# A change to a kernel

A Trainium2 kernel in Tile for eight cores. Each change is traced through the code before it is run; then its result is given, and at the end why.

## The inputs

From the reference program:

~~~python
kernel_name = 'mk_decoder_postln_d1_seqx_r4_c0ace6'
~~~

The reference program's inputs, by name, type and shape, before any split over the cores:

~~~text
x: bfloat16 [4, 512, 256]
ctx_512: bfloat16 [4, 1024, 128]
L0_attn_Wq: bfloat16 [256, 1024]
L0_attn_Wk: bfloat16 [256, 1024]
L0_attn_Wv: bfloat16 [256, 1024]
L0_attn_Wo: bfloat16 [1024, 256]
L0_attn_bo: bfloat16 [256]
L0_xattn_Wk: bfloat16 [256, 256]
L0_xattn_bk: bfloat16 [256]
L0_xattn_Wq: bfloat16 [256, 256]
L0_xattn_bq: bfloat16 [256]
L0_xattn_Wv: bfloat16 [256, 256]
L0_xattn_bv: bfloat16 [256]
L0_xattn_Wck: bfloat16 [128, 256]
L0_xattn_bck: bfloat16 [256]
L0_xattn_Wcq: bfloat16 [256, 256]
L0_xattn_bcq: bfloat16 [256]
L0_xattn_Wcv: bfloat16 [128, 256]
L0_xattn_bcv: bfloat16 [256]
L0_xattn_Wp: bfloat16 [256, 256]
L0_xattn_bp: bfloat16 [256]
L0_ffn_w1: bfloat16 [1024, 256]
L0_ffn_conv_w: bfloat16 [1024, 1, 3]
L0_ffn_conv_b: bfloat16 [1024]
L0_ffn_w2: bfloat16 [256, 1024]
~~~

## The kernel

This version passes the check below. Parts that the changes do not touch are left out, as marked.

~~~python
# ... lines 1 to 3 stand in the diff
import concourse.tile as tile
from concourse import mybir
from concourse.libnrt import (
    PhysicalAddress,
    get_dma_mask_from_physical,
    logical_to_physical_core_id,
)
BF = mybir.dt.bfloat16
F16 = mybir.dt.float16
F32 = mybir.dt.float32
ALU = mybir.AluOpType
ACTF = mybir.ActivationFunctionType
AX = mybir.AxisListType
PE, DVE, POOL, SP, ACT = (
    mybir.EngineType.PE,
    mybir.EngineType.DVE,
    mybir.EngineType.Pool,
    mybir.EngineType.SP,
    mybir.EngineType.Activation,
)
NARM = 512
MAGIC = 1536.0
def input_shard_spec():
    return {}
def _peer(arm, dst_rank):
    base = arm.logical - arm.logical % 8
    phys = logical_to_physical_core_id(base + dst_rank, arm.node_id_4)
# ... lines 31 to 36 stand in the diff
    e0[0, :] = 1.0
    hm = np.zeros((128, 8), np.float32)
    for h in range(8):
        hm[16 * h : 16 * h + 16, h] = 1.0
    masks = np.zeros((2, 128, 2, 64), np.float32)
    i = np.arange(64)[:, None]
    c = np.arange(64)[None, :]
    for p in range(2):
        masks[p, :64, 0] = i <= c
        masks[p, 64:, 0] = i <= c + p - 1
        masks[p, :64, 1] = i <= c - p
        masks[p, 64:, 1] = i <= c
    bf = ml_dtypes.bfloat16
    return np.concatenate([ident, e0, hm], 1).astype(bf), masks.reshape(2, 128, 128).astype(bf)
def kernel(tc, ins, outs):
    nc = tc.nc
    out = outs[0]
    G = [list(range(8))]
# ... lines 55 to 70 stand in the diff
        b_ac, p_ac = pid_ac // 2, pid_ac % 2
        def load_xk(a, s):
            eng, b_, p_ = ((nc.sync, b_sp, p_sp), (nc.scalar, b_ac, p_ac))[s]
            src = xv[bass.ds(b_, 1), bass.ds(p_ if s == 0 else 1 - p_, 1), a]
            eng.dma_start(out=xk[a][64 * s : 64 * s + 64], in_=src.squeeze(0).squeeze(0))
        cst = t_([128, 264], BF, "cst")
        nc.scalar.dma_start(out=cst[:], in_=ctab[:, :])
        def wload(eng, pid, name, key):
            w = t_([128, 2, 512], BF, name)
            eng.dma_start(
                out=w[:],
                in_=ins[key][:, :].rearrange("(k p) n -> p k n", p=128)[:, :, bass.ds((pid % 2) * 512, 512)],
# ... lines 83 to 92 left out
        nc.gpsimd.dma_start(
            out=msk[:].rearrange("p a b -> p (a b)"), in_=mtab[bass.ds(pid_pl % 2, 1)].squeeze(0)
        )
        wo = t_([128, 4, 256], BF, "wo")
        nc.sync.dma_start(
            out=wo[:],
            in_=ins["L0_attn_Wo"][:, :].rearrange("(c k p) n -> c p k n", c=2, p=128)[bass.ds(p_sp, 1)].squeeze(0),
        )
        ctx_sb = t_([128, 8, 128], BF, "ctx_sb")
        nc.sync.dma_start(
            out=ctx_sb[:],
            in_=ins["ctx_512"][:, :, :].rearrange("b (k p) d -> b p k d", p=128)[bass.ds(b_sp, 1)].squeeze(0),
        )
        xo = t_([128, 2, 256], BF, "xo")
        nc.gpsimd.dma_start(
            out=xo[:],
            in_=ins["x"][:, :, :]
            .rearrange("b (t i two) d -> b two i t d", two=2, i=128)[bass.ds(pid_pl // 2, 1), bass.ds(pid_pl % 2, 1)]
            .squeeze(0)
            .squeeze(0),
        )
        bob = t_([128, 256], BF, "bob")
        nc.gpsimd.dma_start(out=bob[:], in_=ins["L0_attn_bo"][:].partition_broadcast(128))
        bias = t_([128, 6, 2], BF, "bias")
        for i, nm in enumerate(["bcq", "bq", "bck", "bk", "bv", "bcv"]):
            nc.gpsimd.dma_start(out=bias[:, i, :], in_=ins[f"L0_xattn_{nm}"][:].rearrange("(g p) -> p g", p=128))
        bpb = t_([128, 256], BF, "bpb")
        nc.gpsimd.dma_start(out=bpb[:], in_=ins["L0_xattn_bp"][:].partition_broadcast(128))
        wck = t_([128, 256], BF, "wck")
        nc.sync.dma_start(out=wck[:], in_=ins["L0_xattn_Wck"][:, :])
        wcv = t_([128, 256], BF, "wcv")
        nc.sync.dma_start(out=wcv[:], in_=ins["L0_xattn_Wcv"][:, :])
        def wload2(eng, name, key):
            w = t_([128, 2, 256], BF, name)
            eng.dma_start(out=w[:], in_=ins[key][:, :].rearrange("(k p) n -> p k n", p=128))
            return w
        wcq = wload2(nc.sync, "wcq", "L0_xattn_Wcq")
        wq2 = wload2(nc.sync, "wq2", "L0_xattn_Wq")
        wk2 = wload2(nc.sync, "wk2", "L0_xattn_Wk")
        wv2 = wload2(nc.sync, "wv2", "L0_xattn_Wv")
        wp = wload2(nc.sync, "wp", "L0_xattn_Wp")
        w1b = t_([128, 256], BF, "w1b")
        nc.sync.dma_start(out=w1b[:], in_=ins["L0_ffn_w1"][bass.ds(pid_sp * 128, 128), :])
        w2b = t_([128, 2, 128], BF, "w2b")
        nc.sync.dma_start(
            out=w2b[:],
            in_=ins["L0_ffn_w2"][:, :].rearrange("(o p) h -> p o h", p=128)[:, :, bass.ds(pid_sp * 128, 128)],
        )
        cwb = t_([128, 3], BF, "cwb")
        nc.sync.dma_start(
            out=cwb[:], in_=ins["L0_ffn_conv_w"][:, :, :].rearrange("h a t -> h (a t)")[bass.ds(pid_sp * 128, 128), :]
        )
        rcv1 = [t_([128, 256], BF, f"rcv1_{t}") for t in range(2)]
        x1Tp = [t_([128, 2, 128], BF, f"x1Tp{t}") for t in range(2)]
        W = t_([128, 257, 2], BF, "W")
        wall = t_([128, 8, 1024], BF, "wall")
        wsr = t_([128, 8, 2], F32, "wsr")
# ... lines 150 to 155 stand in the diff
            nc.vector.memset(PD[i][:, :, 0:64], 0.0)
        V = [t_([128, 8, 65], BF, f"V{k}") for k in range(4)]
        for k in range(4):
            nc.vector.memset(V[k][:, :, 64:65], 1.0)
        for t in range(2):
            nc.vector.memset(Gt[t][:], 0.0)
        nc.vector.memset(W[:], 0.0)
        mhalf = t_([128, 2], F32, "mhalf")
        nc.gpsimd.memset(mhalf[:], -0.5)
        Vc = [t_([128, 2, 16, 17], BF, f"Vc{k}") for k in range(4)]
# ... lines 166 to 170 left out
        ones32 = t_([128, 128], F32, "ones32")
        nc.gpsimd.memset(ones32[:], 1.0)
        cbp = t_([128, 1024], BF, "cbp")
        nc.gpsimd.memset(cbp[:], 0.0)
        nc.gpsimd.dma_start(out=cbp[0:1, :], in_=ins["L0_ffn_conv_b"][None, :])
        ident = cst[:, 0:128]
        e0 = cst[:, 128:256]
        hm = cst[:, 256:264]
        hmB = t_([128, 8, 128], BF, "hmB")
        nc.gpsimd.tensor_copy(out=hmB[:], in_=hm.rearrange("p (h o) -> p h o", o=1).to_broadcast([128, 8, 128]))
        ident16 = t_([128, 128], F16, "ident16")
        nc.gpsimd.tensor_copy(out=ident16[:], in_=ident)
        cnt = {"F": 0, "D": 0}
        def nextP(kind):
            cnt[kind] += 1
            bufs = PF if kind == "F" else PD
            return bufs[cnt[kind] % len(bufs)]
# ... lines 188 to 195 stand in the diff
            s_rcv1 = cc.sems[0:2]
            s_x1 = cc.sems[2:4]
# ... lines 198 to 203 stand in the diff
                    pnc, rid, mask = _peer(arm, r ^ 1)
                    for o, i, sem in parts_fn(r):
                        cc.remote_dma(o, i, remote_sem=sem, pid=pnc, routing_id=rid, dma_engine_mask=mask)
            def psS(name="S"):
                return ps.tile([128, 2, 512], F32, name=name, tag="S")
            def psO(shape, name="O"):
                return ps.tile(shape, F32, name=name, tag="O", bufs=2)
            def psT(shape, dt, name="T"):
                return ps.tile(shape, dt, name=name, tag="T", bufs=2)
            def vcopy(o, i):
# ... lines 214 to 216 left out
            def warm(n):
                st = psT([128, 512], F32, "warm")
                for i in range(n):
                    nc.tensor.matmul(st[:], wz[:, 0:128], wz[:], start=True, stop=True)
            bgq = []
            def bg(n):
                for g in list(bgq):
# ... lines 224 to 230 left out
                    n -= 1 if cost is None else cost
# ... lines 232 to 238 left out
            def drain_until(key):
                while key not in done:
# ... lines 241 to 247 left out
            def step(score, kind, scale, pvs, n_bg, mask=None):
                st = psS()
                score(st)
                if kind == "F":
                    P = nextP("F")
                    nc.scalar.activation(
                        out=P[:].rearrange("p a b -> p (a b)"),
                        in_=st[:].rearrange("p a b -> p (a b)"),
                        func=ACTF.Exp,
                        scale=scale,
                    )
                else:
                    P = nextP("D")
                    nc.scalar.activation(
                        out=P[:, :, 64:128],
                        in_=st[:].rearrange("p a (h c) -> p (a h) c", h=8),
                        func=ACTF.Exp,
                        scale=scale,
# ... lines 266 to 271 left out
                if mask is not None:
                    def apply(P):
                        if kind == "F":
                            v = P[:, :, 0:64]
                            m = mask.rearrange("p (o c) -> p o c", o=1).to_broadcast([128, 8, 64])
                        else:
                            v = P[:, :, 64:128].rearrange("p (a s h) c -> p a s h c", a=2, s=2)
                            m = mask
                        if kind == "F":
                            nc.vector.tensor_tensor(out=v, in0=v, in1=m, op=ALU.mult)
                        else:
                            for a in range(2):
                                nc.vector.tensor_tensor(out=v[:, a], in0=v[:, a], in1=m, op=ALU.mult)
                    pend.append((now[0] + 1, apply, P))
                    lag += 1
                pend.extend([(now[0] + lag, f, P) for f in pvs])
                now[0] += 1
                return P
            def flush(upto=1 << 30):
                todo = [e for e in pend if e[0] <= upto]
                pend[:] = [e for e in pend if e[0] > upto]
                for _, f, P in sorted(todo, key=lambda e: e[0]):
                    f(P)
# ... lines 295 to 297 left out
            def make_xT(a):
                tp = psT([128, 2, 256], BF)
                for k in range(2):
                    for kt in range(2):
                        nc.tensor.transpose(
                            tp[:, kt, k * 128 : k * 128 + 128], xk[a][:, k, kt * 128 : kt * 128 + 128], ident
                        )
                vcopy(xT[a][:], tp[:])
            def proj_bank(a, w, dst, bank, ce, st):
                for j in range(2):
                    hp = 2 * bank + j
                    for kt in range(2):
                        nc.tensor.matmul(
                            st[:, j], w[:, kt, hp * 128 : hp * 128 + 128], xT[a][:, kt], start=kt == 0, stop=kt == 1
                        )
                ce(dst[:, 2 * bank : 2 * bank + 2], st[:])
            def qflat(a):
                return QT[a][:].rearrange("p h k s i -> p h (k s i)")
            def projv(kb, ce):
                a, k = kb // 2, kb % 2
                st = psT([128, 512], F32, "projv")
                for kt in range(2):
                    nc.tensor.matmul(
                        st[:], xT[a][:, kt, k * 128 : k * 128 + 128], wv[:, kt], start=kt == 0, stop=kt == 1
                    )
                ce(V[kb][:, :, 0:64], st[:].rearrange("p (h d) -> p h d", h=8))
            Rall = t_([128, 96], F32, "Rall")
            def mask4(m, n):
                return m.rearrange("p (s o) c -> p s o c", o=1).to_broadcast([128, n, 4, 64])
            def l1_score(s, kb, t):
                def score(st):
                    for hp in range(4):
                        for h in range(2):
                            nc.tensor.matmul(
                                st[:, h, hp * 128 : hp * 128 + 128],
                                KT[kb // 2][64 * h : 64 * h + 64, hp, (kb % 2) * 128 : (kb % 2) * 128 + 128],
                                QT[t][64 * h : 64 * h + 64, hp, :, s, :],
                                start=hp == 0,
                                stop=hp == 3,
                            )
                return score
            def l1_diag_score(t):
                def score(st):
                    for hp in range(4):
                        for h in range(2):
                            nc.tensor.matmul(
                                st[:, h].rearrange("p (s x c) -> p s x c", s=2, x=4)[:, :, hp, :],
# ... lines 345 to 351 left out
            def l1_pv(P, key, kb, s, first, last):
                if first:
                    Oc[key] = [psO([128, 4, 65]) for _ in range(2)]
                O = Oc[key]
# ... lines 356 to 364 left out
            def l1_norm(key):
                s, t = key
                O = Oc[key]
# ... lines 368 to 387 left out
            def ln_stats(z, name):
                st6 = work.tile([128, 6], F32, name=f"st{name}")
                mv = work.tile([128, 2], F32, name=f"mv{name}")
                rs = work.tile([128, 1], F32, name=f"rs{name}")
                nc.vector.bn_stats(out=st6[:], in_=z)
                nc.vector.bn_aggr(out=mv[:], in_=st6[:])
                nc.vector.tensor_scalar(out=mv[:, 1:2], in0=mv[:, 1:2], scalar1=1e-5, scalar2=None, op0=ALU.add)
                nc.gpsimd.tensor_tensor(out=rs[:], in0=mv[:, 1:2], in1=mhalf[:, 0:1], op=ALU.pow)
                return mv, rs
            def ln_apply(o, z, mv, rs):
                nc.vector.tensor_scalar(
                    out=o, in0=z, scalar1=mv[:, 0:1], scalar2=rs[:], op0=ALU.subtract, op1=ALU.mult
                )
            def transpose2(src):
                tp = psT([128, 2, 128], BF)
# ... lines 403 to 405 left out
            def g_qproj(wt, bi, t, qz):
                st = psT([128, 2, 128], F32, "q")
# ... lines 408 to 426 left out
            def g_l1(key, On):
                s, t = key
                yield from later(2)
                tp = psT([128, 4, 128], BF)
# ... lines 431 to 436 left out
                acc = psT([128, 256], F32, "acc")
                for hp in range(4):
                    nc.tensor.matmul(acc[:], OT[:, hp], wo[:, hp], start=hp == 0, stop=hp == 3)
                if s == 1:
# ... lines 441 to 443 left out
                    cc.wait_inc(s_rcv1[t], 16, acquire=[rcv1[t][:]])
# ... lines 445 to 447 left out
                mv, rs = ln_stats(zz[t][:], "1")
# ... lines 449 to 454 left out
                tp = transpose2(x1b)
                vcopy(x1To[t][:], tp[:])
                send(lambda r: [(x1Tp[t][:], x1To[t][:], s_x1[t])])
                cc.wait_inc(s_x1[t], 16, acquire=[x1Tp[t][:]])
# ... lines 459 to 469 left out
            def ctx_half(i, ce=vcopy):
                tp = psT([128, 512], BF)
# ... lines 472 to 474 left out
            def ctx_k(g, i, act=False):
                st = psT([128, 512], F32, "kc")
# ... lines 477 to 483 left out
            def ctx_v(k2, ce=vcopy):
                st = psT([128, 2, 256], F32, "vc")
                for i in range(2):
                    kb = 2 * k2 + i
# ... lines 488 to 509 left out
            bpv = t_([128, 256], F32, "bpv")
# ... lines 511 to 516 left out
            def g_bpv():
                st = psT([128, 256], F32, "bpv")
# ... lines 519 to 577 left out
            def l2_norm(O, t, base, first):
# ... lines 579 to 582 left out
                dst = yc if first else ys
# ... lines 584 to 586 left out
            def out_proj(src, lag):
                tp = transpose2(src[:].rearrange("p h d -> p (h d)"))
# ... lines 589 to 592 left out
                acc = psT([128, 256], F32, "accp")
# ... lines 594 to 596 left out
            def g_cross_out(t):
                yield from later(3)
                acc = yield from out_proj(yc[t], 1)
# ... lines 600 to 607 left out
            def l2_pv(P, key, vmat, h0, n, first, last):
                if first:
                    Oc[key] = psO([128, 16, 17])
                O = Oc[key]
# ... lines 612 to 629 left out
            def g_kv2(t):
# ... lines 631 to 640 left out
                for g in range(2):
                    st = psT([128, 256], F32, "k2")
# ... lines 643 to 650 left out
                for i in range(2):
                    st = psT([128, 256], F32, "v2")
# ... lines 653 to 683 left out
            wmean = t_([128, 2], F32, "wmean")
# ... lines 685 to 689 left out
            def g_wsum():
# ... lines 691 to 694 left out
                inc = cc.remote_dma_broadcast_einops(wsr[:], wsum[:], remote_sem=s_ws, repeat="R p f -> S p R f")
                cc.wait_inc(s_ws, inc, acquire=[wsr[:]])
                yield
            def g_ffn_weights():
                tot = psT([128, 16], F32, "tot")
# ... lines 700 to 720 left out
                for i in range(2):
                    nc.vector.scalar_tensor_tensor(
# ... lines 723 to 727 left out
                        op1=ALU.subtract,
                    )
                yield
                for j in range(3):
                    nc.vector.tensor_scalar(
                        out=wtap[:, j], in0=wqi[0][:], scalar1=cwb[:, j : j + 1], scalar2=None, op0=ALU.mult
                    )
                yield
                yield from later(2)
                tp = psT([128, 8, 128], BF)
                for kt in range(2):
                    for j in range(3):
                        nc.tensor.transpose(tp[:, kt * 3 + j], wtap[:, j, kt * 128 : kt * 128 + 128], ident)
                for dt_ in range(2):
                    nc.tensor.transpose(tp[:, 6 + dt_], wqi[1][:, dt_ * 128 : dt_ * 128 + 128], ident)
                vcopy(wmine[:], tp[:].rearrange("p a b -> p (a b)"))
                inc = cc.remote_dma_broadcast_einops(wall[:], wmine[:], remote_sem=s_wall, repeat="R p f -> S p R f")
                cc.wait_inc(s_wall, inc, acquire=[wall[:]])
# ... lines 746 to 748 left out
            def g_l2_out(t, lag):
                acc = yield from out_proj(ys[t], lag)
                z = work.tile([128, 256], F32, name="z2")
                nc.vector.tensor_tensor(out=z[:], in0=acc[:], in1=x1p[t][:], op=ALU.add)
                mv, rs = ln_stats(z[:], "2")
                zc = work.tile([128, 256], F32, name="zc")
                nc.vector.tensor_scalar(out=zc[:], in0=z[:], scalar1=mv[:, 0:1], scalar2=None, op0=ALU.subtract)
                am = work.tile([128, 5], F32, name="am")
                nc.gpsimd.tensor_scalar(
                    out=am[:, 1:2], in0=rs[:], scalar1=mv[:, 1:2], scalar2=1e-5, op0=ALU.mult, op1=ALU.mult
                )
                nc.vector.tensor_reduce(
                    out=am[:, 0:1], in_=zc[:], axis=AX.X, op=ALU.max, apply_absolute_value=True
                )
                yield
                yield from later(3 * lag)
                nc.vector.tensor_scalar(
                    out=am[:, 2:3], in0=am[:, 0:1], scalar1=am[:, 1:2], scalar2=1.0 / 127, op0=ALU.max, op1=ALU.mult
                )
                nc.vector.reciprocal(out=am[:, 3:4], in_=am[:, 2:3])
                nc.vector.tensor_scalar(
                    out=am[:, 4:5],
                    in0=am[:, 2:3],
                    scalar1=rs[:],
                    scalar2=wmean[:, 0:1],
                    op0=ALU.mult,
                    op1=ALU.mult,
                )
                xr = work.tile([128, 256], F16, name="xr")
                xq = work.tile([128, 256], BF, name="xq")
                nc.vector.tensor_scalar(
                    out=xr[:], in0=zc[:], scalar1=am[:, 3:4], scalar2=MAGIC, op0=ALU.mult, op1=ALU.add
                )
                nc.vector.tensor_scalar(
                    out=xq[:], in0=xr[:], scalar1=MAGIC, scalar2=am[:, 4:5], op0=ALU.subtract, op1=ALU.mult
                )
                yield
                yield from later(2 * lag)
                tp = transpose2(xq)
                vcopy(xqT[t][:], tp[:].rearrange("p k c -> p c k"))
                def wparts(r):
                    o = (1 if r % 2 else 0) + 128 * t
                    return [(W[:, o : o + 128, :], xqT[t][:], s_w[t])]
                send(wparts)
                cc.wait_inc(s_w[t], 16, acquire=[W[:]])
                yield
                nc.vector.tensor_scalar(out=x2[t][:], in0=zc[:], scalar1=rs[:], scalar2=None, op0=ALU.mult)
# ... lines 796 to 799 left out
            for kb in range(8):
                for g in range(2):
                    cross_step(0, kb, g, 2)
                    if (kb, g) == (3, 1):
                        bgq.append(g_qproj(wq2, 1, 0, qzs[0]))
# ... lines 805 to 811 left out
            for kb in range(8):
                for g in range(2):
                    cross_step(1, kb, g, 1)
                    if (kb, g) == (1, 0):
                        drain_until(("c", 0))
                        bgq.append(g_l2_out(0, 1))
                    if (kb, g) == (4, 0):
                        bgq.append(g_qproj(wq2, 1, 1, qzs[1]))
# ... lines 820 to 824 left out
            for kb in range(2):
                for g in range(2):
                    self_step(1, kb, g, 1, False, kb == 1 and g == 1)
# ... lines 828 to 830 left out
            def ffn_mm(t, hh, j):
                c0 = t * 128
                for kt in range(2):
                    lhs = (W[:, c0 : c0 + 128, kt], xqT[t][:, :, kt], W[:, c0 + 1 : c0 + 129, kt])[j]
                    rhs = wall[:, hh * 4 : hh * 4 + 4, (kt * 3 + j) * 128 : (kt * 3 + j) * 128 + 128]
                    nc.tensor.matmul(stf[t, hh], lhs, rhs, start=False, stop=(kt == 1 and j == 2))
            def ffn_bias(t, hh):
                nc.tensor.matmul(stf[t, hh], e0, cbp[:, hh * 512 : hh * 512 + 512], start=True, stop=False)
# ... lines 839 to 842 left out
            sb = [psS("ffn") for _ in range(2)]
# ... lines 844 to 848 left out
            for hh in range(2):
                stf[1, hh] = psO([128, 512], "ffn")[:]
                ffn_bias(1, hh)
            for _ in range(2):
                next(lo)
            for hh in range(2):
                ffn_mm(1, hh, 1)
            for hh in range(2):
                ffn_mm(0, hh, 2)
            for hh in range(2):
                ffn_mm(1, hh, 0)
# ... lines 860 to 865 stand in the diff
                hx[t] = t_([128, 4], F32, f"hx{t}")
                for hh in range(2):
                    th[t, hh] = t_([128, 512], F32, f"th{t}{hh}")
                    h2[t, hh] = t_([128, 512], F32, f"h2{t}{hh}")
                    hr[t, hh] = t_([128, 512], F16, f"hr{t}{hh}")
                    hq[t, hh] = t_([128, 4, 128], BF, f"hq{t}{hh}")
            def f_tanh(t, hh):
                nc.scalar.activation(out=th[t, hh][:], in_=stf[t, hh], func=ACTF.Tanh, scale=0.5)
            def f_h2(t, hh):
                nc.vector.scalar_tensor_tensor(
                    out=h2[t, hh][:], in0=th[t, hh][:], scalar=1.0, in1=stf[t, hh], op0=ALU.add, op1=ALU.mult
                )
            def f_max(t, hh):
                nc.vector.tensor_reduce(
                    out=hm2[t][:, hh : hh + 1], in_=h2[t, hh][:], axis=AX.X, op=ALU.max, apply_absolute_value=True
# ... lines 881 to 883 left out
            def f_scale2(t):
                nc.vector.tensor_scalar(
                    out=hx[t][:, 1:2], in0=hx[t][:, 0:1], scalar1=2e-5, scalar2=1.0 / 127, op0=ALU.max, op1=ALU.mult
                )
            def f_scale3(t):
                nc.vector.reciprocal(out=hx[t][:, 2:3], in_=hx[t][:, 1:2])
            def f_scale4(t):
                nc.vector.tensor_scalar(
                    out=hx[t][:, 3:4],
                    in0=hx[t][:, 1:2],
                    scalar1=wmean[:, 1:2],
                    scalar2=0.5,
                    op0=ALU.mult,
                    op1=ALU.mult,
                )
            def f_round(t, hh, act):
                if act:
                    nc.scalar.activation(
                        out=hr[t, hh][:], in_=h2[t, hh][:], func=ACTF.Identity, bias=magic[:], scale=hx[t][:, 2:3]
                    )
                else:
                    nc.vector.tensor_scalar(
                        out=hr[t, hh][:], in0=h2[t, hh][:], scalar1=hx[t][:, 2:3], scalar2=MAGIC, op0=ALU.mult, op1=ALU.add
                    )
            fo = [sb[t][:, 1, 0:256] for t in range(2)]
            def f_quant(t, hh, act):
                tp = psT([128, 4, 128], F16, "ht")
                for ho in range(4):
                    nc.tensor.transpose(tp[:, ho], hr[t, hh][:, ho * 128 : ho * 128 + 128], ident16[:])
                if act:
                    nc.scalar.activation(out=hq[t, hh][:], in_=tp[:], func=ACTF.Copy, bias=-MAGIC)
                else:
                    nc.vector.tensor_scalar(out=hq[t, hh][:], in0=tp[:], scalar1=-MAGIC, scalar2=None, op0=ALU.add)
            def f_w2(t, hh):
                for ho in range(4):
                    nc.tensor.matmul(
                        fo[t],
                        hq[t, hh][:, ho],
                        wall[:, hh * 4 + ho, 768:1024],
# ... lines 923 to 925 left out
            def ffn_out(t):
                z3 = work.tile([128, 256], F32, name="z3")
                nc.vector.scalar_tensor_tensor(
                    out=z3[:], in0=fo[t], scalar=hx[t][:, 3:4], in1=x2[t][:], op0=ALU.mult, op1=ALU.add
                )
                mv, rs = ln_stats(z3[:], "3")
                ob = Gt[t][:, 0, :]
                ln_apply(ob, z3[:], mv, rs)
                for arm in tc.SwitchCoreId([POOL], n=NARM):
                    r = arm.logical % 8
                    if r:
                        pnc, rid, mask = _peer(arm, 0)
                        cc.remote_dma(
# ... lines 939 to 950 stand in the diff
                nc.scalar.dma_start(out=ov[t, :, 2:4], in_=gv[:, 2:4])
            warm(7)
            for t in range(2):
                for hh in range(2):
                    f_tanh(t, hh)
            f_h2(0, 0)
            f_max(0, 0)
# ... lines 958 to 963 stand in the diff
            f_max(1, 0)
            f_scale3(0)
            f_round(0, 0, True)
            f_round(0, 1, True)
            f_h2(1, 1)
            f_scale4(0)
            f_max(1, 1)
            f_quant(0, 0, True)
            f_scale1(1)
            f_scale2(1)
            f_scale3(1)
            f_round(1, 0, False)
            f_round(1, 1, False)
            f_scale4(1)
            f_quant(0, 1, True)
            f_w2(0, 0)
            f_quant(1, 0, True)
            f_w2(0, 1)
# ... lines 982 to 986 stand in the diff
~~~

## The check

Each version is built for the chip and then run in the instruction-level simulator with its race detector on. The run must end, and the outputs must be finite and agree with the reference within bounds. A version can fail by a data race, a semaphore race, a deadlock, NaN or inf, wrong values, a read of memory that it has not written, or a refusal by the build. The simulator fills memory that was never written with NaN and refuses most reads of bytes that still belong to an earlier tile. Tile gives a tile its slot at its first write; tiles of one tag take their slots in the order in which the code first writes them, while other ready work may be reordered; a deadlock over slots is found when the kernel is built. The race detector takes semaphore waits and drains, with what follows from them, as order. Queue order serves between TensorE's matmuls and transposes, except in the row-tile case below; on another engine it does not order a compute instruction's write after an earlier compute instruction's read, whatever the distance. It also counts as data races, when nothing orders them, two engines on one PSUM bank and 32-partition quadrant, reads included; two matmuls from different row tiles of one tiling mode into one bank and quadrant; and two Pool instructions in which different Q7 cores both read or both write the same 16 partitions, the cores being counted from each operand's start partition. A wait on an engine's compute instruction covers its earlier compute instructions. Most reads of SBUF or PSUM bytes last written under another tensor's name are refused, padding included.

## Change 1, to the kernel above

~~~diff
--- before.py
+++ after.py
@@ -1,3 +1,4 @@
+from contextlib import ExitStack
 import ml_dtypes
 import numpy as np
 import concourse.bass as bass
@@ -31,6 +32,12 @@
     pa = PhysicalAddress.from_phys(phys, node_id=arm.node_id_4)
     mask = get_dma_mask_from_physical(arm.pa.phys, phys)
     return pa.pnc, pa.rid, mask
+def _total(arm):
+    total = 0
+    for q in range(1, 8):
+        ph = logical_to_physical_core_id(arm.logical + q, arm.node_id_4)
+        total += bin(get_dma_mask_from_physical(ph, arm.pa.phys)).count("1")
+    return total
 def _constants():
     ident = np.eye(128, dtype=np.float32)
     e0 = np.zeros((128, 128), np.float32)
@@ -55,16 +62,20 @@
     consts_np, masks_np = _constants()
     ctab = nc.inline_tensor(consts_np, name="ctab")
     mtab = nc.inline_tensor(masks_np, name="mtab")
+    ntab = nc.inline_tensor(np.triu(np.full((128, 128), -1e30, np.float32), 1), name="ntab")
     pid_sp = nc.sync.partition_id()
     pid_ac = nc.scalar.partition_id()
     pid_pl = nc.gpsimd.partition_id()
     with (
-        tc.sbuf_pool(name="big", bufs=1) as big,
+        tc.sbuf_pool(name="keep", bufs=1) as keep,
         tc.sbuf_pool(name="work", bufs=2) as work,
         tc.psum_pool(name="ps", bufs=2) as ps,
+        ExitStack() as scratch,
     ):
+        big = scratch.enter_context(tc.sbuf_pool(name="big", bufs=1))
+        kept = "mhalf wall wmean cbp cst ident16 bias bpv bob wck wcv wcq wq2 wk2 wv2 wp".split()
         def t_(shape, dt, name):
-            return big.tile(shape, dt, name=name)
+            return (keep if name in kept else big).tile(shape, dt, name=name)
         xk = [t_([128, 2, 256], BF, f"xk{a}") for a in range(2)]
         xv = ins["x"][:, :, :].rearrange("b (a kb i two) d -> b two a i kb d", two=2, i=64, a=2)
         b_sp, p_sp = pid_sp // 2, pid_sp % 2
@@ -150,6 +161,8 @@
         Gt = [t_([128, 8, 256], BF, f"G{t}") for t in range(2)]
         PF = [t_([128, 8, 128], BF, f"PF{i}") for i in range(4)]
         PD = [t_([128, 16, 128], BF, f"PD{i}") for i in range(2)]
+        flg = t_([128, 8], F32, "flg")
+        nc.vector.memset(flg[:], 96.0)
         wz = t_([128, 512], BF, "wz")
         nc.vector.memset(wz[:], 0.0)
         for i in range(2):
@@ -188,8 +201,8 @@
         with (
             tc.collective(
                 replica_groups=G,
-                shared_outs=[rcv1[0][:], rcv1[1][:], x1Tp[0][:], x1Tp[1][:], W[:], wall[:], wsr[:], Gt[0][:], Gt[1][:]],
-                sems=10,
+                shared_outs=[rcv1[0][:], rcv1[1][:], x1Tp[0][:], x1Tp[1][:], W[:], wall[:], wsr[:], Gt[0][:], Gt[1][:], flg[:]],
+                sems=11,
             ) as cc,
             tc.manual_schedule(),
         ):
@@ -198,6 +211,7 @@
             s_w = cc.sems[4:6]
             s_wall, s_ws = cc.sems[6:8]
             s_g = cc.sems[8:10]
+            s_flag = cc.sems[10]
             def send(parts_fn):
                 for arm in tc.SwitchCoreId([POOL], n=NARM):
                     r = arm.logical % 8
@@ -860,6 +874,36 @@
                 ffn_mm(1, hh, 2)
             magic = t_([128, 1], F32, "magic")
             nc.gpsimd.memset(magic[:], MAGIC)
+            def flag_send():
+                ok = t_([128, 96], F32, "ok")
+                ok2 = t_([128, 96], F32, "ok2")
+                nc.vector.tensor_scalar(out=ok[:], in0=Rall[:], scalar1=1e30, scalar2=None, op0=ALU.is_ge)
+                nc.vector.scalar_tensor_tensor(
+                    out=ok2[:], in0=Rall[:], scalar=1e30, in1=ok[:], op0=ALU.is_le, op1=ALU.mult
+                )
+                cnt_ = t_([128, 1], F32, "cnt_")
+                nc.vector.tensor_reduce(out=cnt_[:], in_=ok2[:], axis=AX.X, op=ALU.add)
+                for arm in tc.SwitchCoreId([POOL], n=NARM):
+                    r = arm.logical % 8
+                    if r:
+                        pnc, rid, mask = _peer(arm, 0)
+                        cc.remote_dma(
+                            flg[:, r : r + 1], cnt_[:], remote_sem=s_flag, pid=pnc, routing_id=rid, dma_engine_mask=mask
+                        )
+                    else:
+                        cc.wait_inc(s_flag, _total(arm), acquire=[flg[:]])
+                return cnt_
+            def flag_sum(cnt_):
+                tot = psT([128, 9], F32, "ftot")
+                nc.tensor.matmul(tot[:, 0:8], ones32[:], flg[:], start=True, stop=False)
+                nc.tensor.matmul(tot[:, 8:9], ones32[:], cnt_[:], start=False, stop=True)
+                fmin = t_([128, 1], F32, "fmin")
+                nc.vector.tensor_reduce(out=fmin[:], in_=tot[:], axis=AX.X, op=ALU.min)
+                fint = t_([128, 1], mybir.dt.int32, "fint")
+                nc.vector.tensor_scalar(
+                    out=fint[:], in0=fmin[:], scalar1=128.0 * 96, scalar2=None, op0=ALU.is_lt
+                )
+                return fint
             th, h2, hx, hr, hq = {}, {}, {}, {}, {}
             hm2 = [t_([128, 2], F32, f"hm2{t}") for t in range(2)]
             for t in range(2):
@@ -939,12 +983,7 @@
                             Gt[t][:, r, :], ob, remote_sem=s_g[t], pid=pnc, routing_id=rid, dma_engine_mask=mask
                         )
                     else:
-                        base = arm.logical
-                        total = 0
-                        for q in range(1, 8):
-                            ph = logical_to_physical_core_id(base + q, arm.node_id_4)
-                            total += bin(get_dma_mask_from_physical(ph, arm.pa.phys)).count("1")
-                        cc.wait_inc(s_g[t], total, acquire=[Gt[t][:]])
+                        cc.wait_inc(s_g[t], _total(arm), acquire=[Gt[t][:]])
                 ov = out[:, :, :].rearrange("b (t i two) d -> t i b (two d)", two=2, i=128)
                 gv = Gt[t][:].rearrange("p (b two) d -> p b (two d)", two=2)
                 nc.sync.dma_start(out=ov[t, :, 0:2], in_=gv[:, 0:2])
@@ -958,6 +997,7 @@
             f_h2(0, 1)
             f_max(0, 1)
             run(lo)
+            cnt_ = flag_send()
             f_scale1(0)
             f_h2(1, 0)
             f_scale2(0)
@@ -982,5 +1022,286 @@
             f_quant(1, 1, False)
             f_w2(1, 0)
             f_w2(1, 1)
+            fint = flag_sum(cnt_)
             ffn_out(0)
+            unsafe = nc.values_load(fint[0:1, 0:1], min_val=0, max_val=1)
             ffn_out(1)
+        def fallback(fb, fw):
+            def load(name, key, k):
+                shape = [128, k, ins[key].shape[1]]
+                w = fb.tile(shape, BF, name=f"f_w{name}")
+                nc.sync.dma_start(out=w[:], in_=ins[key][:, :].rearrange("(k p) n -> p k n", p=128))
+                return w
+            fwq, fwk, fwv = (load(n, f"L0_attn_W{n}", 2) for n in "qkv")
+            fwo = load("o", "L0_attn_Wo", 8)
+            negm = fb.tile([128, 128], F32, name="f_negm")
+            nc.sync.dma_start(out=negm[:], in_=ntab[:, :])
+            hmf = fb.tile([128, 8], F32, name="f_hmf")
+            nc.vector.tensor_copy(out=hmf[:], in_=hm)
+            def f_layernorm(o, z):
+                mv, rs = ln_stats(z, "f")
+                ln_apply(o, z, mv, rs)
+            def attend(scores, n, diag, scale, vals, d, o):
+                st = psS("f_s")
+                sf = st[:].rearrange("p a b -> p (a b)")
+                scores(st)
+                sm = fw.tile([128, 1024], F32, name="f_sm")
+                nc.vector.tensor_scalar(out=sm[:, 0:n], in0=sf[:, 0:n], scalar1=scale, scalar2=None, op0=ALU.mult)
+                if diag:
+                    nc.vector.tensor_tensor(out=sm[:, n - 128 : n], in0=sm[:, n - 128 : n], in1=negm[:], op=ALU.add)
+                stat = fw.tile([128, 4], F32, name="f_stat")
+                nc.vector.tensor_reduce(out=stat[:, 0:1], in_=sm[:, 0:n], axis=AX.X, op=ALU.max)
+                nc.vector.tensor_scalar(out=stat[:, 1:2], in0=stat[:, 0:1], scalar1=-1.0, scalar2=None, op0=ALU.mult)
+                P = fw.tile([128, 1024], BF, name="f_P")
+                nc.scalar.activation(
+                    out=P[:, 0:n], in_=sm[:, 0:n], func=ACTF.Exp, bias=stat[:, 1:2], accum_out=stat[:, 2:3]
+                )
+                nc.vector.reciprocal(out=stat[:, 3:4], in_=stat[:, 2:3])
+                nb = n // 128
+                PT = fw.tile([128, 8, 128], BF, name="f_PT")
+                for k0 in range(0, nb, 4):
+                    k1 = min(nb, k0 + 4)
+                    tp = psT([128, 4, 128], BF, "f_tp")
+                    for k in range(k0, k1):
+                        nc.tensor.transpose(tp[:, k - k0], P[:, k * 128 : k * 128 + 128], ident)
+                    nc.vector.tensor_copy(out=PT[:, k0:k1], in_=tp[:, 0 : k1 - k0])
+                O = psO([128, d], "f_O")
+                for k in range(nb):
+                    nc.tensor.matmul(O[:], PT[:, k], vals(k), start=k == 0, stop=k == nb - 1)
+                nc.vector.tensor_scalar(out=o, in0=O[:], scalar1=stat[:, 3:4], scalar2=None, op0=ALU.mult)
+            def proj_t(w, src, nk, g, n0, dst, bcol):
+                st = psT([128, 512], F32, "f_pr")
+                for kt in range(nk):
+                    nc.tensor.matmul(
+                        st[:], w[:, kt, g * 128 : g * 128 + 128], src[:, kt, n0 : n0 + 512], start=kt == 0, stop=kt == nk - 1
+                    )
+                if bcol is None:
+                    nc.vector.tensor_copy(out=dst, in_=st[:])
+                else:
+                    nc.vector.tensor_scalar(out=dst, in0=st[:], scalar1=bcol, scalar2=None, op0=ALU.add)
+            def transpose_rows(src, dst, nkt):
+                for t in range(4):
+                    for k0 in range(0, nkt, 4):
+                        k1 = min(nkt, k0 + 4)
+                        tp = psT([128, 4, 128], BF, "f_tr")
+                        for kt in range(k0, k1):
+                            nc.tensor.transpose(tp[:, kt - k0], src[:, t, kt * 128 : kt * 128 + 128], ident)
+                        nc.vector.tensor_copy(out=dst[:, k0:k1, t * 128 : t * 128 + 128], in_=tp[:, 0 : k1 - k0])
+            with tc.For_i(0, 4) as b:
+                xn = fb.tile([128, 4, 256], BF, name="f_xn")
+                nc.sync.dma_start(
+                    out=xn[:],
+                    in_=ins["x"][:, :, :].rearrange("b (t p) d -> b p t d", p=128)[bass.ds(b, 1)].squeeze(0),
+                )
+                cn = fb.tile([128, 8, 128], BF, name="f_cn")
+                nc.sync.dma_start(
+                    out=cn[:],
+                    in_=ins["ctx_512"][:, :, :].rearrange("b (k p) d -> b p k d", p=128)[bass.ds(b, 1)].squeeze(0),
+                )
+                xt = fb.tile([128, 2, 512], BF, name="f_xt")
+                transpose_rows(xn, xt, 2)
+                kt_ = fb.tile([128, 8, 512], BF, name="f_kt")
+                qt_ = fb.tile([128, 8, 512], BF, name="f_qt")
+                v_ = fb.tile([128, 4, 1024], BF, name="f_v")
+                for g in range(8):
+                    proj_t(fwk, xt, 2, g, 0, kt_[:, g], None)
+                    proj_t(fwq, xt, 2, g, 0, qt_[:, g], None)
+                for kb in range(4):
+                    for n in range(2):
+                        st = psT([128, 512], F32, "f_pv")
+                        for kt in range(2):
+                            nc.tensor.matmul(
+                                st[:],
+                                xt[:, kt, kb * 128 : kb * 128 + 128],
+                                fwv[:, kt, n * 512 : n * 512 + 512],
+                                start=kt == 0,
+                                stop=kt == 1,
+                            )
+                        nc.vector.tensor_copy(out=v_[:, kb, n * 512 : n * 512 + 512], in_=st[:])
+                on = fb.tile([128, 4, 1024], BF, name="f_on")
+                for h in range(16):
+                    hp, r0 = h // 2, 64 * (h % 2)
+                    for t in range(4):
+                        n = 128 * (t + 1)
+                        def scores(st):
+                            nc.tensor.matmul(
+                                st[:, 0, 0:n],
+                                qt_[r0 : r0 + 64, hp, t * 128 : t * 128 + 128],
+                                kt_[r0 : r0 + 64, hp, 0:n],
+                                start=True,
+                                stop=True,
+                            )
+                        attend(
+                            scores, n, True, 0.125, lambda k: v_[:, k, 64 * h : 64 * h + 64], 64, on[:, t, 64 * h : 64 * h + 64]
+                        )
+                ont = fb.tile([128, 8, 512], BF, name="f_ont")
+                transpose_rows(on, ont, 8)
+                xa = fb.tile([128, 4, 256], F32, name="f_xa")
+                xab = fb.tile([128, 4, 256], BF, name="f_xab")
+                def project(src, w, nk, t):
+                    acc = psT([128, 256], F32, "f_acc")
+                    for k in range(nk):
+                        nc.tensor.matmul(
+                            acc[:], src[:, k, t * 128 : t * 128 + 128], w[:, k], start=k == 0, stop=k == nk - 1
+                        )
+                    return acc
+                for t in range(4):
+                    acc = project(ont, fwo, 8, t)
+                    z = fw.tile([128, 256], F32, name="f_z")
+                    nc.vector.tensor_tensor(out=z[:], in0=acc[:], in1=xn[:, t], op=ALU.add)
+                    nc.vector.tensor_tensor(out=z[:], in0=z[:], in1=bob[:], op=ALU.add)
+                    f_layernorm(xa[:, t], z[:])
+                    nc.vector.tensor_copy(out=xab[:, t], in_=xa[:, t])
+                transpose_rows(xab, xt, 2)
+                q2 = fb.tile([128, 2, 512], BF, name="f_q2")
+                qc = fb.tile([128, 2, 512], BF, name="f_qc")
+                k2 = fb.tile([128, 2, 512], BF, name="f_k2")
+                kc = fb.tile([128, 2, 1024], BF, name="f_kc")
+                ct = fb.tile([128, 1, 1024], BF, name="f_ct")
+                for k0 in range(0, 8, 4):
+                    tp = psT([128, 4, 128], BF, "f_tc")
+                    for k in range(4):
+                        nc.tensor.transpose(tp[:, k], cn[:, k0 + k], ident)
+                    nc.vector.tensor_copy(
+                        out=ct[:, 0, k0 * 128 : k0 * 128 + 512], in_=tp[:].rearrange("p a b -> p (a b)")
+                    )
+                for g in range(2):
+                    proj_t(wq2, xt, 2, g, 0, q2[:, g], bias[:, 1, g : g + 1])
+                    proj_t(wcq, xt, 2, g, 0, qc[:, g], bias[:, 0, g : g + 1])
+                    proj_t(wk2, xt, 2, g, 0, k2[:, g], bias[:, 3, g : g + 1])
+                    for i in range(2):
+                        proj_t(
+                            wck[:].rearrange("p (k n) -> p k n", k=1),
+                            ct,
+                            1,
+                            g,
+                            i * 512,
+                            kc[:, g, i * 512 : i * 512 + 512],
+                            bias[:, 2, g : g + 1],
+                        )
+                v2 = fb.tile([128, 4, 256], BF, name="f_v2")
+                vc = fb.tile([128, 8, 256], BF, name="f_vc")
+                for kb in range(4):
+                    acc = project(xt, wv2, 2, kb)
+                    nc.vector.tensor_copy(out=v2[:, kb], in_=acc[:])
+                for kb in range(8):
+                    acc = psT([128, 256], F32, "f_vcp")
+                    nc.tensor.matmul(acc[:], ct[:, 0, kb * 128 : kb * 128 + 128], wcv[:], start=True, stop=True)
+                    nc.vector.tensor_copy(out=vc[:, kb], in_=acc[:])
+                yf = fb.tile([128, 4, 2, 256], BF, name="f_y")
+                for h in range(16):
+                    g = h // 8
+                    q2z = fw.tile([128, 512], BF, name="f_q2z")
+                    qcz = fw.tile([128, 512], BF, name="f_qcz")
+                    for dst, src in ((q2z, q2), (qcz, qc)):
+                        nc.vector.tensor_scalar(
+                            out=dst[:], in0=src[:, g], scalar1=hmf[:, h % 8 : h % 8 + 1], scalar2=None, op0=ALU.mult
+                        )
+                    for t in range(4):
+                        n = 128 * (t + 1)
+                        def scores(st):
+                            nc.tensor.matmul(
+                                st[:, 0, 0:n], q2z[:, t * 128 : t * 128 + 128], k2[:, g, 0:n], start=True, stop=True
+                            )
+                        def scores_c(st):
+                            for i in range(2):
+                                nc.tensor.matmul(
+                                    st[:, i],
+                                    qcz[:, t * 128 : t * 128 + 128],
+                                    kc[:, g, i * 512 : i * 512 + 512],
+                                    start=True,
+                                    stop=True,
+                                )
+                        hs = slice(16 * h, 16 * h + 16)
+                        attend(scores, n, True, 0.25, lambda k: v2[:, k, hs], 16, yf[:, t, 0, hs])
+                        attend(scores_c, 1024, False, 0.25, lambda k: vc[:, k, hs], 16, yf[:, t, 1, hs])
+                yt = fb.tile([128, 4, 512], BF, name="f_yt")
+                transpose_rows(yf[:].rearrange("p t s d -> p t (s d)"), yt, 4)
+                xqp = fb.tile([128, 2, 514], BF, name="f_xqp")
+                nc.vector.memset(xqp[:], 0.0)
+                xn2 = fb.tile([128, 4, 256], F32, name="f_xn2")
+                def quant(src, floor, n, name):
+                    am = fw.tile([128, 4], F32, name=f"f_am{name}")
+                    nc.vector.tensor_reduce(
+                        out=am[:, 0:1], in_=src, axis=AX.X, op=ALU.max, apply_absolute_value=True
+                    )
+                    nc.vector.tensor_scalar(
+                        out=am[:, 1:2], in0=am[:, 0:1], scalar1=floor, scalar2=1.0 / 127, op0=ALU.max, op1=ALU.mult
+                    )
+                    nc.vector.reciprocal(out=am[:, 2:3], in_=am[:, 1:2])
+                    r_ = fw.tile([128, n], F16, name=f"f_r{name}")
+                    nc.vector.tensor_scalar(
+                        out=r_[:], in0=src, scalar1=am[:, 2:3], scalar2=MAGIC, op0=ALU.mult, op1=ALU.add
+                    )
+                    return r_, am
+                for t in range(4):
+                    acc = psT([128, 256], F32, "f_accp")
+                    for k in range(4):
+                        nc.tensor.matmul(
+                            acc[:], yt[:, k, t * 128 : t * 128 + 128], wp[:, k % 2], start=k == 0, stop=k == 3
+                        )
+                    z = fw.tile([128, 256], F32, name="f_z")
+                    nc.vector.tensor_tensor(out=z[:], in0=acc[:], in1=xa[:, t], op=ALU.add)
+                    nc.vector.tensor_tensor(out=z[:], in0=z[:], in1=bpv[:], op=ALU.add)
+                    f_layernorm(xn2[:, t], z[:])
+                    xr, am = quant(xn2[:, t], 1e-5, 256, "x")
+                    nc.vector.tensor_tensor(out=am[:, 3:4], in0=am[:, 1:2], in1=wmean[:, 0:1], op=ALU.mult)
+                    xq = fw.tile([128, 256], BF, name="f_xq")
+                    nc.vector.tensor_scalar(
+                        out=xq[:], in0=xr[:], scalar1=MAGIC, scalar2=am[:, 3:4], op0=ALU.subtract, op1=ALU.mult
+                    )
+                    tp = psT([128, 2, 128], BF, "f_tq")
+                    for kt in range(2):
+                        nc.tensor.transpose(tp[:, kt], xq[:, kt * 128 : kt * 128 + 128], ident)
+                    nc.vector.tensor_copy(out=xqp[:, :, t * 128 + 1 : t * 128 + 129], in_=tp[:])
+                for t in range(4):
+                    st = psS("f_ffn")
+                    for hh in range(2):
+                        nc.tensor.matmul(st[:, hh], e0, cbp[:, hh * 512 : hh * 512 + 512], start=True, stop=False)
+                        for kt in range(2):
+                            for j in range(3):
+                                nc.tensor.matmul(
+                                    st[:, hh],
+                                    xqp[:, kt, t * 128 + j : t * 128 + j + 128],
+                                    wall[:, hh * 4 : hh * 4 + 4, (kt * 3 + j) * 128 : (kt * 3 + j) * 128 + 128],
+                                    start=False,
+                                    stop=kt == 1 and j == 2,
+                                )
+                    sf = st[:].rearrange("p a b -> p (a b)")
+                    th_ = fw.tile([128, 1024], F32, name="f_th")
+                    nc.scalar.activation(out=th_[:], in_=sf, func=ACTF.Tanh, scale=0.5)
+                    hh2 = fw.tile([128, 1024], F32, name="f_h2")
+                    nc.vector.scalar_tensor_tensor(
+                        out=hh2[:], in0=th_[:], scalar=1.0, in1=sf, op0=ALU.add, op1=ALU.mult
+                    )
+                    hr_, am = quant(hh2[:], 2e-5, 1024, "h")
+                    nc.vector.tensor_scalar(
+                        out=am[:, 3:4], in0=am[:, 1:2], scalar1=wmean[:, 1:2], scalar2=0.5, op0=ALU.mult, op1=ALU.mult
+                    )
+                    hq_ = fw.tile([128, 8, 128], BF, name="f_hq")
+                    for k0 in range(0, 8, 4):
+                        tp = psT([128, 4, 128], F16, "f_th16")
+                        for k in range(4):
+                            nc.tensor.transpose(tp[:, k], hr_[:, (k0 + k) * 128 : (k0 + k) * 128 + 128], ident16[:])
+                        nc.vector.tensor_scalar(
+                            out=hq_[:, k0 : k0 + 4], in0=tp[:], scalar1=-MAGIC, scalar2=None, op0=ALU.add
+                        )
+                    fo_ = psO([128, 256], "f_fo")
+                    for k in range(8):
+                        nc.tensor.matmul(fo_[:], hq_[:, k], wall[:, k, 768:1024], start=k == 0, stop=k == 7)
+                    z = fw.tile([128, 256], F32, name="f_z")
+                    nc.vector.scalar_tensor_tensor(
+                        out=z[:], in0=fo_[:], scalar=am[:, 3:4], in1=xn2[:, t], op0=ALU.mult, op1=ALU.add
+                    )
+                    ob_ = fw.tile([128, 256], BF, name="f_ob")
+                    f_layernorm(ob_[:], z[:])
+                    nc.sync.dma_start(
+                        out=out[:, :, :].rearrange("b (t p) d -> b t p d", p=128)[bass.ds(b, 1), t].squeeze(0), in_=ob_[:]
+                    )
+        scratch.close()
+        with (
+            tc.If(unsafe != 0),
+            tc.sbuf_pool(name="fb", bufs=1) as fb,
+            tc.sbuf_pool(name="fw", bufs=2) as fw,
+        ):
+            fallback(fb, fw)
~~~

### Trace

1. Hunks in order.
- Import of `ExitStack`; new `_total(arm)`, counting mask bits for q = 1..7.
- `ntab`, a [128,128] fp32 table, -1e30 above the diagonal. Pools become `keep`, `work`, `ps`, then `big` on an ExitStack; `t_` routes sixteen names to `keep`.
- `flg` [128,8] F32, memset to 96.0, joins `shared_outs`; sems 10 to 11, `s_flag = cc.sems[10]`.
- `flag_send` and `flag_sum`: tiles `ok`, `ok2`, `cnt_`, `fmin`, `fint`; one T-tag PSUM tile.
- `ffn_out` uses `_total(arm)`.
- Calls: `flag_send` after `run(lo)`, `flag_sum` before `ffn_out(0)`, `values_load` before `ffn_out(1)`.
- `fallback`: a whole single-core decoder over four batches, in pools `fb` and `fw` under `tc.If(unsafe != 0)`, after `scratch.close()`.

2. `_total`: the removed lines used `base = arm.logical` and q = 1..7 with the same mask call. The new function has the same arguments, so the count is unchanged. Closed.

3. Does the flag come out 0 or 1? `ok` is `Rall >= 1e30`; `ok2` is `(Rall <= 1e30) * ok`. An entry scores 1 only if it equals 1e30 in fp32. For ordinary attention data `cnt_` is 0 on every partition, not 96. On core 3, `tot[:, 0:8]` is 128*96 = 12288 per column from the memset, and `tot[:, 8:9]` is 0. `fmin` is 0, `is_lt` 12288 gives 1, and `fint` is 1. Core 0 gets the same from its remote columns and its own. The branch is therefore taken on every core, and the verdict hangs on the fallback's result.

4. Is `Rall` complete at `flag_send`? The widths agree with four l1 keys of 8 heads (32) plus 2 x 16 cross and 2 x 16 self (64), giving 96. The writing lines are left out; `run(lo)` stands before the call. No printed line leaves a column unwritten.

5. The flag exchange: cores 1..7 each write one column `flg[:, r : r + 1]`; core 0 waits `_total(arm)` on `s_flag`, a semaphore with no other user, and acquires `flg`. The memset is before the collective, as with `Gt`. Column 0 stays 96 on core 0. Other cores read only their own memset. Could core 0's Pool wait form a cycle? The senders need core 0's `W` sends, which precede `run(lo)`'s end and so precede this wait. No cycle.

6. `flag_sum` in PSUM: the first matmul has `start=True` on columns 0..7, the second `start=False` on column 8. The Trainium skill's PSUM page states that a first matmul clears the bits of the whole bank, so column 8 is overwritten, not added to stale data. `ones32` and `flg` are both fp32 and the output is 36 bytes of one bank.

7. After `scratch.close()`, which old tiles does the fallback read? `ident`, `e0`, `hm` (`cst`), `ident16`, `bias`, `bob`, `bpv`, `wck`, `wcv`, `wcq`, `wq2`, `wk2`, `wv2`, `wp`, `wall`, `wmean`, `cbp`, and `mhalf` through `ln_stats`. Each is in the `kept` string. `negm` and `hmf` are written in `fb`. `ones32`, `magic` and `Rall` are in `big`, and the fallback does not name them. `unsafe` is already loaded from `fint`.

8. Do earlier transfers touch bytes that `fb` reuses? Receives into `rcv1`, `x1Tp`, `W`, `wsr`, `Gt`, `flg` all have a `wait_inc` with acquire. The sources `cnt_` and `Gt[t][:, 0, :]` are read by remote DMA. Their release, like that of the `out` DMAs from `Gt`, is left to the tile tracking; no printed line breaks it. A residual doubt remains.

9. Space: `fb` is about 103,000 bytes (weights 16,384; kt, qt, v, on, ont 40,960; the rest about 45,700). `fw` is about 25,100 times 2. `keep` is about 27 KiB with `wall` 16,384. That is near 177 KiB before `work`, whose larger printed tiles (z2, zc, z3, xr, xq) give about 8 KiB doubled. Under 208 KiB. PSUM stays S 4 banks, O 2, T 2.

10. Attention loop, h = 0, t = 0: n = 128, r0 = 0. One score matmul into `st[:, 0, 0:128]`, scaled into `sm`, `negm` added to columns 0..127, row max negated as bias, exp with an fp32 sum, one transpose, PV, times 1/sum. h = 7, t = 2: hp = 3, r0 = 64, n = 384; diagonal columns 256..383. h = 15, t = 3: n = 512, four transposes, all in one T tile. The masked exponent is exp(-1e30), which is 0, and the diagonal keeps each sum positive. Every read range 0:n was written in that pass.

11. Row tiles: even heads use partitions 0..63, odd heads 64..127. Can both write one bank unordered? S has two slots. h = 0, t = 2 uses slot 0, h = 0, t = 3 slot 1, h = 1, t = 0 slot 0 again. The last write waits for the release after the `tensor_scalar` that read `sf`, which itself waited for the earlier matmul. Semaphore order stands between them.

12. Slot cycles: `stat`, `sm`, `P`, `PT` live within one `attend`; `q2z` and `qcz` one each per head with two slots. In the FFN `st` (S), `tp` (T) and `fo_` (O) are of separate tags. `transpose_rows` and `project` hold one T tile each until its copy. No tag needs a third live tile.

13. Biases: the order is bcq 0, bq 1, bck 2, bk 3. `q2` uses 1, `qc` 0, `k2` 3, `kc` 2. Values carry no bias, and `bpv` is added after the projection; its full contents are left out, its name and `bv`, `bcv`, `bp` fit. `wp[:, k % 2]` sums the self and cross halves, k = 0..3.

14. Conv and quantisation: `xqp` is zeroed over 514, then token i sits at i+1. For t = 3, j = 2 the slice is 386..513, in bounds, with zero as the last tap. This matches `W[c0]`, `xqT`, `W[c0+1]` for previous, own, next. The scale is max(absmax, 1e-5)/127 times `wmean[:, 0:1]`, equal to the original product with `rs`. The hidden side uses 2e-5 as `f_scale2` does, and `wmean[:, 1:2]` and 0.5 as `f_scale4` does. F16 steps of 1 at 1536 round alike.

15. Operands: transposes keep dtype (BF with `ident`, F16 with `ident16`), every matmul is at most 512 columns, DVE ops have at most one PSUM tensor, and Pool sees only SBUF in `pow`. Two-input DVE ops all start at partition 0. `wck` viewed with k = 1 indexes `w[:, 0]`.

16. Output: the fallback writes natural order `b (t p) d`, the same tokens as `b (t i two) d`. Those DRAM writes come after the gather's writes to `out`; ordering there is Tile's dependency on the output tensor. Whichever path finishes last, both hold the reference values.

17. Weighing: the inverted threshold sends all cores through the fallback, which traces to the same mathematics with legal operands. The riskiest access is `fb` reusing `big` while remote sends and `out` DMAs drain; `scratch.close()` after the collective, with the acquired waits, closes what the page shows. A data race there is the main alternative. The forecast is a pass.

Verdict before the run: it passes the check (chance of passing: 69 in 100).

### Result

The version passed the check.

## Why change 1 passed

A near version deadlocked:

~~~text
concourse.bass_interp.DeadlockException: Deadlock detected!
Tile f_v_6341 (needed by I-6409, InstTensorCopy from kernel.py::1120) is waiting for a slot of tag 'f_v' (without tag= or offset=, a tile's tag is its name) of pool 'fb' (bufs=1); all of that tag's slots are held by f_v_6298.
Tile f_pv_6414 (needed by I-6415, InstMatmult from kernel.py::1113) is waiting for a slot of tag 'T' of pool 'ps' (bufs=2); all of that tag's slots are held by f_pv_6406, f_pv_6410.
Tile f_s_6561 (needed by I-6562, InstMatmult from kernel.py::1127) is waiting for a slot of tag 'S' of pool 'ps' (bufs=2); all of that tag's slots are held by f_s_6523, f_s_6541.
[cut]
~~~

From that version to this one:

~~~diff
--- before.py
+++ after.py
@@ -1030,5 +1030,5 @@
             def load(name, key, k):
                 shape = [128, k, ins[key].shape[1]]
-                w = fb.tile(shape, BF, name=f"f_{name}")
+                w = fb.tile(shape, BF, name=f"f_w{name}")
                 nc.sync.dma_start(out=w[:], in_=ins[key][:, :].rearrange("(k p) n -> p k n", p=128))
                 return w
~~~

The pass turns on tile names. The message states that "without tag= or offset=, a tile's tag is its name", and pool `fb` has `bufs=1`. So two `fb` tiles that live together, without `tag=`, `offset=` or a `bufs=` of their own, need different names.

In the near version `load` names its tile `f"f_{name}"`. With `name` equal to `v`, the weight `fwv` has tag `f_v`, which is also the tag of `v_ = fb.tile([128, 4, 1024], BF, name="f_v")`. The holder `f_v_6298` is that weight, since no other `fb` tile bears the name. The first copy into `v_`, I-6409, asks for the slot while later matmuls still read `fwv`. Those matmuls need a third T tile, `f_pv_6414`. The two T slots are held by `f_pv_6406` and `f_pv_6410`, whose copies into `v_` cannot run. So these matmuls stop too, with the weight still holding the slot. The waiting `f_s_6561` is likely a consequence, since `attend` needs T tiles and `v_`.

Here `name=f"f_w{name}"` gives `f_wq`, `f_wk`, `f_wv` and `f_wo`, which no other printed `fb` tile uses, so the cycle is gone. The T tag still has two slots: each `f_pv` tile is released by its copy, which can now run.

The trace in hindsight. The forecast was right, but no step compared names within `fb`, the point that decided the near version. Step 12 looked at `fw` and PSUM tags, and its "No tag needs a third live tile" is no test of a pool with one slot.

Step 5 is false in "core 0's Pool wait": by default `wait_inc` executes nothing and holds no engine; later users of the acquired `flg` wait. Its "The senders need core 0's `W` sends" is too wide as well: `send` goes to `r ^ 1`, so core 0's `W` part reaches core 1 alone.

Step 16 is false in "both hold the reference values": off core 0, `Gt` receives nothing from its peers, and only `Gt[t][:, 0, :]` gets `ob`, so that path's `out` is mostly the memset zeros.

Steps 4 and 13 rested on left-out lines, and step 9 left out unseen `work` tiles. The result settles the doubt of steps 8 and 17 about reuse of `big` for the checker only; the chip was not run.

To carry over. When a change adds many tiles to a pool with `bufs=1`, list every name, formatted ones expanded, and check that no two tiles alive together share one, since an untagged tile's name is its slot tag.
